# A change to a kernel

A Trainium2 kernel in raw Bass. Each change is traced through the code before it is run; then its result is given, and at the end why.

## The inputs

The reference program's inputs, by name, type and shape:

~~~text
x: float32 [3327, 256]
adj: float32 [3327, 3327]
L0_gnn_W1: float32 [256, 64]
L0_gnn_W2: float32 [64, 64]
L0_gnn_W3: float32 [256, 64]
L0_gnn_U1: float32 [2, 256, 256]
L0_gnn_U2: float32 [2, 256, 256]
L0_gnn_U3: float32 [2, 256, 256]
L0_gnn_gamma: float32 [256]
L0_gnn_beta: float32 [256]
L2_gnn_W: float32 [256]
L3_gnn_weight: float32 [256, 256]
L3_gnn_bias: float32 [256]
~~~

## The kernel

This version passes the check below. Parts that the changes do not touch are left out, as marked.

~~~python
from contextlib import ExitStack
import concourse.bass as bass
from concourse import mybir
F32, F16, I32 = mybir.dt.float32, mybir.dt.float16, mybir.dt.int32
ALU = mybir.AluOpType
ACT = mybir.ActivationFunctionType
AX = mybir.AxisListType
P = 128
N = 3327
T = (N + P - 1) // P
NP = T * P
D = 256
DK = 64
HALF = T // 2
CH = HALF * P
LC = 512
NLC = (NP + LC - 1) // LC
STEPS = 2
LN_EPS = 1e-5
P_NUC = 0.9
SCALE_A = 256.0
SCALE_P = 4096.0
SCALE_U = 64.0
T_LOW, T_HIGH = 2.5e-5, 1.1
BISECT = (7, 10)
SEG = 13
SEGW = NP // SEG
SORTED = 32
EXACT = 44
def graph_kernel(nc, x, adj_t, adj_n, W1, W2, W3, U1, U2, U3, gamma, beta, wl2, wl3, bias, out):
    ctx = ExitStack()
    with ctx:
        def sb(name, shape, dt=F32):
            return ctx.enter_context(nc.sbuf_tensor(name, shape, dt))
        def sem(name):
            return ctx.enter_context(nc.semaphore(name))
        def dram(name, shape, dt):
            return nc.dram_tensor(name, shape, dt, kind="Internal").ap()
        dx_h = dram("dx_h", [NP, D], F16)
        dx_l = dram("dx_l", [NP, D], F16)
        d_h = dram("d_h", [NP, D], F32)
        d_y = dram("d_y", [NP, D], F32)
        m0h = sb("m0h", [P, T, D + 2], F16)
        m0l = sb("m0l", [P, T, D], F16)
        wide = sb("wide", [P, 4 * T * D // 2])
        fbh = wide[:, 0:T * D].bitcast(F16).rearrange("p (t c) -> p t c", t=T)
        fbl = wide[:, T * D:2 * T * D].bitcast(F16).rearrange("p (t c) -> p t c", t=T)
# ... lines 48 to 55 left out
        xt_h = e[:, :].bitcast(F16).rearrange("p (d n) -> p d n", d=2)
        pb = sb("pb", [P, 2, NP], F16)
        xt_l = pb
        win = pb[:, :, :].rearrange("p s n -> p (s n)").bitcast(F32)
        mask = pb[:, 0, :].rearrange("p (b c) -> p b c", b=2)
        pt = sb("pt", [P, 2, T, P], F16)
# ... lines 62 to 64 left out
        dump = sb("dump", [P, NP], F16)
        u_h = sb("u_h", [P, 12, D], F16)
        u_l = sb("u_l", [P, 12, D], F16)
        ut_h = sb("ut_h", [P, 12, P], F16)
        ut_l = sb("ut_l", [P, 12, P], F16)
        r2h = sb("r2h", [P, 3 * D], F16)
        r2l = sb("r2l", [P, 3 * D], F16)
        stage = sb("stage", [P, 2, D + 2])
        wq_h = sb("wq_h", [P, 5, P], F16)
        wq_l = sb("wq_l", [P, 5, P], F16)
        w3_s = sb("w3_s", [P, 2, D])
        w3_h = sb("w3_h", [P, 2, D], F16)
        w3_l = sb("w3_l", [P, 2, D], F16)
        gam = sb("gam", [P, D])
        bet = sb("bet", [P, D])
        w2r = sb("w2r", [P, D])
        bia = sb("bia", [P, D])
        ident = sb("ident", [P, P], F16)
        colsum = sb("colsum", [P, T])
        rrs = sb("rrs", [P, T])
        rcs = sb("rcs", [P, T])
        dis = sb("dis", [P, T])
# ... lines 87 to 103 left out
        def psum(name, cols=LC):
            return ctx.enter_context(nc.psum_tensor(name, [P, cols], F32))
        lg = [psum(f"lg{i}") for i in range(3)]
        accs = [psum("acc0"), psum("acc1")]
        acc_p = psum("acc_p")
        acc_z = psum("acc_z")
        acc_x = psum("acc_x")
        sp_steps = sem("sp_steps")
        x_in, w_in, u_in = sem("x_in"), sem("w_in"), sem("u_in")
        consts_made = sem("consts_made")
        wq_hi, wq_split, u_hi, u_lo = sem("wq_hi"), sem("wq_split"), sem("u_hi"), sem("u_lo")
        var_ready, std_ready = sem("var_ready"), sem("std_ready")
        relu_ready, m0_hi, m0_lo = sem("relu_ready"), sem("m0_hi"), sem("m0_lo")
        h_out = sem("h_out")
        xt_in, m0_in = sem("xt_in"), sem("m0_in")
        prj_ready, prj_taken = sem("prj_ready"), sem("prj_taken")
        logit_ready, logit_taken = sem("logit_ready"), sem("logit_taken")
        negmax_ready, exp_done = sem("negmax_ready"), sem("exp_done")
        kept_ready, ph_done, pl_done = sem("kept_ready"), sem("ph_done"), sem("pl_done")
        pth_in, ptl_in = sem("pth_in"), sem("ptl_in")
        attn_ready, attn_taken = sem("attn_ready"), sem("attn_taken")
        a_in = [sem("a_in0"), sem("a_in1")]
        hi_done, lo_done, col_done = sem("hi_done"), sem("lo_done"), sem("col_done")
        chunk_used = sem("chunk_used")
        s_taken = sem("s_taken")
        fb_made = sem("fb_made")
        xa_out = sem("xa_out")
        h_in, y_made, y_out = sem("h_in"), sem("y_made"), sem("y_out")
        ut_in, z_ready = sem("ut_in"), sem("z_ready")
        cnt_taken, root_ready = sem("cnt_taken"), sem("root_ready")
        op_made, op_t = sem("op_made"), sem("op_t")
        g_ready, g_made = sem("g_ready"), sem("g_made")
        row_made, row_out = sem("row_made"), sem("row_out")
        def wait(eng, s, v):
            if not (isinstance(v, int) and v <= 0):
                eng.wait_ge(s, v)
        def dma_wait(sp, s, v):
            wait(sp, s, v)
            if not isinstance(v, int):
                sp.sem_inc(sp_steps, 1)
        def chunk(pass_no, i, b):
            return 2 * T * pass_no + 2 * i + b
        def rows(d, i):
            return d[bass.ts(i, P), :]
        def tiles(d):
            return d.rearrange("(t p) c -> p t c", p=P)
        wst = e[:, 0:5 * P]
        ust = pt[:, :, :, :].rearrange("p s t c -> p (s t c)").bitcast(F32)[:, 0:12 * D]
        block = ctx.enter_context(nc.Block())
        @block.sync
        def _(sp):
            def load_a(pass_no, i, b):
                g = chunk(pass_no, i, b)
                src = adj_n if pass_no == 4 else adj_t
                dma_wait(sp, hi_done, g - 1)
                dma_wait(sp, lo_done, g - 1)
                if pass_no == 0:
                    dma_wait(sp, col_done, g - 1)
                elif pass_no == 1 and isinstance(i, int) and i == 0:
                    dma_wait(sp, col_done, 2 * T)
                sp.dma_start(a32[:, b, :], src[i, :, b, :]).then_inc(a_in[b], 16)
# ... lines 165 to 180 left out
            for b in range(2):
                load_a(0, 0, b)
            dma_wait(sp, m0_lo, 1)
            sp.dma_start(tiles(d_h), xr).then_inc(h_out, 16)
            sp.dma_start(tiles(dx_h), m0h[:, :, 0:D]).then_inc(h_out, 16)
            sp.dma_start(tiles(dx_l), m0l[:, :, :]).then_inc(h_out, 16)
            dma_wait(sp, h_out, 48)
            dma_wait(sp, wq_split, 1)
            def transposed_operand():
                sp.dma_start_transpose(xt_h, dx_h).then_inc(xt_in, 16)
                sp.dma_start_transpose(xt_l[:, :, :], dx_l).then_inc(xt_in, 16)
            def transposed_weights(s, i):
                dma_wait(sp, ph_done, s * T + i + 1)
                dma_wait(sp, attn_ready, s * T + i)
                if s == 0 and isinstance(i, int) and i == 0:
                    dma_wait(sp, u_lo, 1)
                sp.dma_start_transpose(pt[:, 0, :, :], pb[:, 0, :]).then_inc(pth_in, 16)
                dma_wait(sp, pl_done, s * T + i + 1)
                sp.dma_start_transpose(pt[:, 1, :, :], pb[:, 1, :]).then_inc(ptl_in, 16)
            def attention_rows_out(i):
                dma_wait(sp, attn_taken, i + 1)
                sp.dma_start(rows(dx_h, i), r2h[:, 2 * D:3 * D]).then_inc(xa_out, 16)
                sp.dma_start(rows(dx_l, i), r2l[:, 2 * D:3 * D]).then_inc(xa_out, 16)
            def next_chunks(s, i):
                last = isinstance(i, int) and i == T - 1
                for b in range(2):
                    load_a(s + 1 if last else s, 0 if last else i + 1, b)
            transposed_operand()
            def step0(i):
                next_chunks(0, i)
                if not (isinstance(i, int) and i == 0):
                    attention_rows_out(i - 1)
                transposed_weights(0, i)
            step0(0)
            step0(1)
            with sp.Fori(2, T - 1) as i:
# ... lines 217 to 220 left out
            dma_wait(sp, chunk_used, 2 * T)
            sp.dma_start(m0h[:, :, 0:D], tiles(dx_h)).then_inc(m0_in, 16)
            sp.dma_start(m0l[:, :, :], tiles(dx_l)).then_inc(m0_in, 16)
            transposed_operand()
            def hidden_in(i):
                dma_wait(sp, y_made, i)
                sp.dma_start(stage[:, 0, 0:D], rows(d_h, i)).then_inc(h_in, 16)
            def operands_now(i):
                dma_wait(sp, attn_taken, T + i + 1)
                dma_wait(sp, s_taken, T + i + 1)
                sp.dma_start_transpose(ut_h[:, 6:12, :], r2h[:, :]).then_inc(ut_in, 16)
                sp.dma_start_transpose(ut_l[:, 6:12, :], r2l[:, :]).then_inc(ut_in, 16)
            def operands_before(i):
                dma_wait(sp, z_ready, i)
                sp.dma_start_transpose(ut_h[:, 0:4, :], fbh[:, i, :]).then_inc(ut_in, 16)
                sp.dma_start_transpose(ut_l[:, 0:4, :], fbl[:, i, :]).then_inc(ut_in, 16)
                sp.dma_start_transpose(ut_h[:, 4:6, :], m0h[:, i, 0:D]).then_inc(ut_in, 16)
                sp.dma_start_transpose(ut_l[:, 4:6, :], m0l[:, i, :]).then_inc(ut_in, 16)
            def y_rows_out(i):
                dma_wait(sp, y_made, i + 1)
                sp.dma_start(rows(d_y, i), stage[:, 1, 0:D]).then_inc(y_out, 16)
            def step1(i):
                next_chunks(1, i)
                if isinstance(i, int) and i == 0:
                    dma_wait(sp, fb_made, 1)
                    dma_wait(sp, m0_in, 32)
                    operands_before(i)
                    transposed_weights(1, i)
                    return
                hidden_in(i - 1)
                operands_now(i - 1)
                operands_before(i)
                transposed_weights(1, i)
                y_rows_out(i - 1)
            step1(0)
            step1(1)
            with sp.Fori(2, T - 1) as i:
                step1(i)
            step1(T - 1)
            hidden_in(T - 1)
            operands_now(T - 1)
            y_rows_out(T - 1)
            dma_wait(sp, y_out, 16 * T)
            sp.dma_start(xr, tiles(x)).then_inc(x_in, 16)
            sp.dma_start(yr, tiles(d_y)).then_inc(x_in, 16)
            def hidden_transposed(i):
                dma_wait(sp, op_made, T + i + 1)
                dma_wait(sp, g_ready, i)
                sp.dma_start_transpose(ut_h[:, 0:2, :], r2h[:, 0:D]).then_inc(op_t, 16)
                sp.dma_start_transpose(ut_l[:, 0:2, :], r2l[:, 0:D]).then_inc(op_t, 16)
            def result_out(i):
                dma_wait(sp, row_made, i + 1)
                sp.dma_start(rows(out, i), xr[:, i, :]).then_inc(row_out, 16)
            for pass_no in (2, 3, 4):
                def layer(i, pass_no=pass_no):
                    if not (pass_no == 4 and isinstance(i, int) and i == T - 1):
                        next_chunks(pass_no, i)
                    if not (isinstance(i, int) and i == 0):
                        if pass_no == 3:
                            hidden_transposed(i - 1)
                        if pass_no == 4:
                            result_out(i - 1)
                layer(0)
                layer(1)
                with sp.Fori(2, T - 1) as i:
                    layer(i)
                layer(T - 1)
                if pass_no == 3:
                    hidden_transposed(T - 1)
            result_out(T - 1)
            dma_wait(sp, row_out, 16 * T)
        @block.gpsimd
        def _(pool):
            pool.memset(ident[:, :], 0.0)
            pool.memset(m0h[:, :, D:D + 2], 1.0)
            pool.memset(ones[:, :], 1.0)
            pool.memset(flag[:, :], 0.0)
            pool.memset(pen[:, :], 0.0)
            pool.memset(eps[:, :], LN_EPS)
            pool.drain()
            pool.affine_select(out=ident[:, :], in_=ident[:, :], compare_op=ALU.not_equal, fill=SCALE_A,
                               base=0, pattern=[[-1, P]], channel_multiplier=1).then_inc(consts_made, 1)
            pool.wait_ge(h_out, 48)
            pool.memset(csum, 0.0)
            pool.drain()
            with pool.Fori(0, T) as i:
                for b in range(2):
                    half = slice(b * HALF, (b + 1) * HALF)
                    pool.wait_ge(a_in[b], 16 * (i + 1))
                    pool.tensor_tensor(csum[:, half, :], csum[:, half, :],
                                       a32[:, b, :].rearrange("p (t c) -> p t c", t=HALF),
                                       ALU.add).then_inc(col_done, 1)
        @block.scalar
        def _(act):
            def split_hi(pass_no, i, b):
                act.wait_ge(a_in[b], 16 * (T * pass_no + i + 1))
                wait(act, chunk_used, chunk(pass_no, i, b) - 1)
                act.activation(a_h[:, b, :], a32[:, b, :], ACT.Copy, scale=SCALE_A).then_inc(hi_done, 1)
            def roots(n):
                act.wait_ge(var_ready, n)
                act.activation(rstd[:, :], mean[:, :, 1], ACT.Sqrt, bias=eps[:, 0:1]).then_inc(std_ready, 1)
            def operand_hi(n, src):
                act.wait_ge(relu_ready, n)
                act.activation(m0h[:, :, 0:D], src, ACT.Copy).then_inc(m0_hi, 1)
            act.wait_ge(w_in, 16 * 13)
            act.activation(wq_h[:, :, :].rearrange("p a c -> p (a c)"), wst, ACT.Copy, scale=SCALE_U)
            act.activation(w3_h[:, :, :], w3_s[:, :, :], ACT.Copy, scale=SCALE_U).then_inc(wq_hi, 1)
            act.wait_ge(consts_made, 1)
            roots(1)
            operand_hi(1, xr)
            act.wait_ge(u_in, 16 * 6)
            act.activation(u_h[:, :, :].rearrange("p a c -> p (a c)"), ust, ACT.Copy, scale=SCALE_U).then_inc(u_hi, 1)
            for s in range(STEPS):
                def scores(i, s=s):
                    for b in range(2):
                        split_hi(s, i, b)
                    act.wait_ge(negmax_ready, s * T + i + 1)
                    act.activation(e[:, 0:N], e[:, 0:N], ACT.Exp, bias=col["negmax"],
                                   accum_out=col["Z"]).then_inc(exp_done, 1)
                    act.wait_ge(kept_ready, s * T + i + 1)
                    act.activation(pb[:, 0, :], e[:, :], ACT.Copy, scale=SCALE_P).then_inc(ph_done, 1)
                scores(0)
                with act.Fori(1, T) as i:
                    scores(i)
            roots(2)
            roots(3)
            operand_hi(2, yr)
            act.wait_ge(var_ready, 4)
            act.activation(dis[:, :], rcs[:, :], ACT.Sqrt).then_inc(std_ready, 1)
            for pass_no in (2, 3, 4):
                def root(i, pass_no=pass_no):
                    if pass_no == 2:
                        act.wait_ge(cnt_taken, i + 1)
                        act.activation(col["cnt"], stage[:, 1, D:D + 1], ACT.Sqrt).then_inc(root_ready, 1)
                    if pass_no < 4:
                        act.wait_ge(var_ready, 4 + T * (pass_no - 2) + i + 1)
                        act.activation(rstd[:, 0:1], mean[:, 0, 1:2], ACT.Sqrt, bias=eps[:, 0:1]).then_inc(std_ready, 1)
                for b in range(2):
                    split_hi(pass_no, 0, b)
                with act.Fori(1, T) as i:
                    for b in range(2):
                        split_hi(pass_no, i, b)
                    root(i - 1)
                root(T - 1)
        @block.vector
        def _(v):
            def ts(*a, **k):
                return v.tensor_scalar(*a, **k)
            def split_lo(pass_no, i, b):
                g = chunk(pass_no, i, b)
                v.wait_ge(hi_done, g + 1)
                v.scalar_tensor_tensor(a_l[:, b, :], a32[:, b, :], SCALE_A, a_h[:, b, :],
                                       ALU.mult, ALU.subtract).then_inc(lo_done, 1)
# ... lines 374 to 398 left out
            v.wait_ge(m0_hi, 1)
            v.tensor_tensor(m0l[:, :, :], xr, m0h[:, :, 0:D], ALU.subtract).then_inc(m0_lo, 1)
            v.wait_ge(u_hi, 1)
            v.scalar_tensor_tensor(u_l[:, :, :].rearrange("p a c -> p (a c)"), ust, SCALE_U,
                                   u_h[:, :, :].rearrange("p a c -> p (a c)"), ALU.mult, ALU.subtract).then_inc(u_lo, 1)
            v.wait_ge(h_out, 48)
            def projections(s):
                qh, ql = dump[0:DK, 0:LC], dump[0:DK, LC:2 * LC]
                for c in range(NLC):
                    w = min(LC, NP - c * LC)
                    cols = slice(c * LC, c * LC + w)
                    n = 3 * (NLC * s + c)
                    v.wait_ge(prj_ready, n + 1)
                    ts(k_h[:, cols], acc_x[:, 0:w], 1 / SCALE_U, None, ALU.mult)
                    v.drain()
                    v.scalar_tensor_tensor(k_l[:, cols], acc_x[:, 0:w], 1 / SCALE_U, k_h[:, cols],
                                           ALU.mult, ALU.subtract).then_inc(prj_taken, 1)
                    v.wait_ge(prj_ready, n + 2)
                    ts(qh[:, 0:w], acc_z[0:DK, 0:w], 1 / SCALE_U, None, ALU.mult)
                    v.drain()
                    v.scalar_tensor_tensor(ql[:, 0:w], acc_z[0:DK, 0:w], 1 / SCALE_U, qh[:, 0:w],
                                           ALU.mult, ALU.subtract).then_inc(prj_taken, 1)
                    v.wait_ge(prj_ready, n + 3)
                    ts(q_s[:, cols], acc_p[:, 0:w], 1 / SCALE_U, None, ALU.mult)
                    v.drain()
                    v.scalar_tensor_tensor(q_s[DK:P, cols], acc_p[DK:P, 0:w], 1 / SCALE_U, q_s[DK:P, cols],
                                           ALU.mult, ALU.subtract).then_inc(prj_taken, 1)
            def take_logits(s, i):
# ... lines 427 to 434 left out
                v.drain()
                ts(col["negmax"], col["negmax"], -1.0, None, ALU.mult).then_inc(negmax_ready, 1)
            def mass_above(t, name="F"):
                v.scalar_tensor_tensor(dump[:, 0:N], e[:, 0:N], t, e[:, 0:N], ALU.is_gt, ALU.mult,
                                       accum_out=col[name])
                v.drain()
            def find_threshold(s, i):
                ratio = [(T_HIGH / T_LOW) ** (0.5 ** (k + 1)) for k in range(BISECT[s])]
                ts(col["c"], col["Z"], P_NUC, None, ALU.mult)
                v.memset(col["mid"], T_LOW * ratio[0])
                v.drain()
                for k in range(BISECT[s]):
                    mass_above(col["mid"])
                    if k < BISECT[s] - 1:
                        up, down = ratio[k + 1], ratio[k + 1] / ratio[k]
                    else:
                        up, down = ratio[k] * (1 + 4e-6), 1 + 4e-6
                    ts(col["g"], col["F"], col["c"], up - down, ALU.is_ge, ALU.mult)
                    v.drain()
                    v.scalar_tensor_tensor(col["mid"], col["g"], down, col["mid"], ALU.add, ALU.mult)
                    v.drain()
                wait(v, pth_in, 16 * (s * T + i))
                wait(v, ptl_in, 16 * (s * T + i))
                v.scalar_tensor_tensor(win[:, 0:NP], e[:, :], col["mid"], e[:, :], ALU.is_le, ALU.mult,
                                       accum_out=col["gl"])
                v.drain()
# ... lines 461 to 541 left out
            def weights_lo(s, i):
                v.wait_ge(ph_done, s * T + i + 1)
                v.scalar_tensor_tensor(pb[:, 1, :], e[:, :], SCALE_P, pb[:, 0, :],
                                       ALU.mult, ALU.subtract).then_inc(pl_done, 1)
            def take_s(s, i):
                v.drain()
                v.wait_ge(chunk_used, chunk(s, i, 1) + 1)
                acc = accs[0]
                if s == 0:
                    one = bass.ds(i, 1)
                    ts(col["deg"], acc[:, D:D + 1], SCALE_A * 1e-12, None, ALU.max)
                    v.drain()
                    v.reciprocal(rrs[:, one], col["deg"])
                    v.drain()
                    ts(fbh[:, i, 0:D], acc[:, 0:D], rrs[:, one], None, ALU.mult)
                    v.drain()
                    v.scalar_tensor_tensor(fbl[:, i, 0:D], acc[:, 0:D], rrs[:, one], fbh[:, i, 0:D],
                                           ALU.mult, ALU.subtract).then_inc(s_taken, 1)
                else:
                    one = bass.ds(i, 1)
                    wait(v, ut_in, 96 * i)
                    ts(r2h[:, 0:D], acc[:, 0:D], rrs[:, one], None, ALU.mult)
                    ts(r2h[:, D:2 * D], acc[:, D:2 * D], rcs[:, one], None, ALU.mult)
                    v.drain()
                    v.scalar_tensor_tensor(r2l[:, 0:D], acc[:, 0:D], rrs[:, one], r2h[:, 0:D],
                                           ALU.mult, ALU.subtract)
                    v.scalar_tensor_tensor(r2l[:, D:2 * D], acc[:, D:2 * D], rcs[:, one], r2h[:, D:2 * D],
                                           ALU.mult, ALU.subtract).then_inc(s_taken, 1)
            def norm_factor():
                v.drain()
                ts(col["rz"], col["Zk"], SCALE_P, None, ALU.mult)
                v.drain()
                v.reciprocal(col["rz"], col["rz"])
                v.drain()
            def take_attention(s, i):
                v.wait_ge(attn_ready, s * T + i + 1)
                if s == 0:
                    wait(v, xa_out, 32 * i)
                ts(r2h[:, 2 * D:3 * D], acc_p[:, 0:D], col["rz"], None, ALU.mult)
                v.drain()
                v.scalar_tensor_tensor(r2l[:, 2 * D:3 * D], acc_p[:, 0:D], col["rz"], r2h[:, 2 * D:3 * D],
                                       ALU.mult, ALU.subtract).then_inc(attn_taken, 1)
                v.drain()
            def take_z(i):
                v.drain()
                v.wait_ge(z_ready, i + 1)
                v.wait_ge(h_in, 16 * (i + 1))
                wait(v, y_out, 16 * i)
                v.scalar_tensor_tensor(stage[:, 1, 0:D], acc_z[:, 0:D], 1 / SCALE_U, stage[:, 0, 0:D],
                                       ALU.mult, ALU.add).then_inc(y_made, 1)
            for s in range(STEPS):
# ... lines 593 to 619 left out
                def head(i, s=s):
                    take_logits(s, i)
                    for b in range(2):
                        split_lo(s, i, b)
                    v.drain()
                    v.wait_ge(exp_done, s * T + i + 1)
                def tail(i, s=s):
                    weights_lo(s, i)
                    take_s(s, i)
                head(0)
                find_threshold(s, 0)
                tail(0)
                norm_factor()
                def tile(i, s=s):
                    head(i)
                    take_attention(s, i - 1)
                    find_threshold(s, i)
                    weights_lo(s, i)
                    if s == 1:
                        take_z(i - 1)
                    take_s(s, i)
                    norm_factor()
# ... lines 642 to 664 left out
            for pass_no in (2, 3, 4):
# ... lines 666 to 684 left out
                def finish(i, pass_no=pass_no):
# ... lines 686 to 716 left out
                    if pass_no == 2:
# ... lines 718 to 722 left out
                        v.tensor_tensor(m1[:, 1, i, :], stage[:, 1, 0:D], m1[:, 0, i, :],
                                        ALU.subtract).then_inc(op_made, 1)
                    else:
                        wait(v, op_t, 32 * i)
                        ts(r2h[:, 0:D], stage[:, 1, 0:D], 0.0, None, ALU.max)
                        v.drain()
                        v.scalar_tensor_tensor(r2l[:, 0:D], stage[:, 1, 0:D], 0.0, r2h[:, 0:D],
                                               ALU.max, ALU.subtract).then_inc(op_made, 1)
                def weighted(i):
                    v.drain()
                    v.wait_ge(g_ready, i + 1)
                    ts(stage[:, 1, 0:D], acc_x[:, 0:D], dis[:, bass.ds(i, 1)], 1 / SCALE_U, ALU.mult, ALU.mult)
                    v.drain()
# ... lines 736 to 739 left out
                def layer(i, pass_no=pass_no):
                    chunk_lo(i, 0)
                    take(i - 1)
                    chunk_lo(i, 1)
                    if pass_no == 3 and not (isinstance(i, int) and i < 2):
                        weighted(i - 2)
                    finish(i - 1)
# ... lines 747 to 758 left out
        def _(pe):
            mm = pe.matmul
            def three(out, wh, wl, mh, ml, start, stop):
                mm(out, wh, mh, start=start, stop=False)
                mm(out, wh, ml, start=False, stop=False)
                return mm(out, wl, mh, start=False, stop=stop)
            def projections(s):
                pe.wait_ge(xt_in, 32 * (s + 1))
                pe.wait_ge(wq_split, 1)
                for c in range(NLC):
                    w = min(LC, NP - c * LC)
                    cols = slice(c * LC, c * LC + w)
                    n = 3 * (NLC * s + c)
                    wait(pe, prj_taken, n)
                    for d in range(2):
                        last = three(acc_x[:, 0:w], wq_h[:, 2 + d, :], wq_l[:, 2 + d, :], xt_h[:, d, cols],
                                     xt_l[:, d, cols], d == 0, d == 1)
                    last.then_inc(prj_ready, 1)
                    for d in range(2):
                        last = three(acc_z[0:DK, 0:w], wq_h[:, d, 0:DK], wq_l[:, d, 0:DK], xt_h[:, d, cols],
                                     xt_l[:, d, cols], d == 0, d == 1)
                    last.then_inc(prj_ready, 1)
                    pe.wait_ge(prj_taken, n + 2)
                    three(acc_p[:, 0:w], wq_h[0:DK, 4, :], wq_l[0:DK, 4, :], dump[0:DK, 0:w],
                          dump[0:DK, LC:LC + w], True, True).then_inc(prj_ready, 1)
            def logits(s, i):
                for c in range(NLC):
                    w = min(LC, N - c * LC)
                    n = NLC * (s * T + i) + c
                    if c < 3:
                        wait(pe, logit_taken, NLC * (s * T + i))
                    else:
                        pe.wait_ge(logit_taken, n - 2)
                    mm(lg[c % 3][:, 0:w], q_s[:, bass.ts(i, P)], k_h[:, c * LC:c * LC + w], start=True, stop=False)
                    mm(lg[c % 3][:, 0:w], q_s[:, bass.ts(i, P)], k_l[:, c * LC:c * LC + w], start=False,
                       stop=True).then_inc(logit_ready, 1)
            def attention(s, i):
                pe.wait_ge(pth_in, 16 * (s * T + i + 1))
                pe.wait_ge(ptl_in, 16 * (s * T + i + 1))
                wait(pe, attn_taken, s * T + i)
                for kt in range(T):
                    last = three(acc_p[:, 0:D], pt[:, 0, kt, :], pt[:, 1, kt, :], m0h[:, kt, 0:D], m0l[:, kt, :],
                                 kt == 0, kt == T - 1)
                last.then_inc(attn_ready, 1)
            def adjacency(pass_no, i):
                wait(pe, s_taken, T * pass_no + i)
                acc = accs[0]
                if pass_no == 0:
# ... lines 807 to 811 left out
                for b in range(2):
# ... lines 813 to 815 left out
                    for k in range(HALF):
# ... lines 817 to 831 left out
                        if pass_no == 2:
                            wm = mask[:, b, k * P:(k + 1) * P]
                            mm(accs[1][:, 0:width], wm, mh, start=(kt == 0), stop=False)
                            last = mm(accs[1][:, 0:D], wm, ml, start=False, stop=final)
                    last.then_inc(chunk_used, 1)
            def u_products(i):
                pe.wait_ge(ut_in, 96 * (i + 1))
                wait(pe, y_made, i)
                for d in range(12):
                    last = three(acc_z[:, 0:D], ut_h[:, d, :], ut_l[:, d, :], u_h[:, d, :], u_l[:, d, :],
                                 d == 0, d == 11)
                last.then_inc(z_ready, 1)
            pe.wait_ge(consts_made, 1)
            for s in range(STEPS):
                projections(s)
                pe.wait_ge(prj_taken, 3 * NLC * (s + 1))
                if s == 0:
                    pe.wait_ge(m0_lo, 1)
                    pe.wait_ge(u_lo, 1)
                else:
# ... lines 852 to 855 left out
                def tile(i, s=s):
                    logits(s, i)
                    attention(s, i - 1)
                    adjacency(s, i)
                    if s == 1:
                        u_products(i - 1)
# ... lines 862 to 865 left out
                if s == 1:
                    u_products(T - 1)
            def weight_product(i):
                pe.wait_ge(op_t, 32 * (i + 1))
                wait(pe, g_made, i)
                for d in range(2):
                    last = three(acc_x[:, 0:D], ut_h[:, d, :], ut_l[:, d, :], w3_h[:, d, :], w3_l[:, d, :],
                                 d == 0, d == 1)
                last.then_inc(g_ready, 1)
            for pass_no in (2, 3, 4):
                if pass_no == 2:
                    pe.wait_ge(m0_lo, 2)
                if pass_no == 3:
                    pe.wait_ge(op_made, T)
                if pass_no == 4:
                    pe.wait_ge(g_made, T)
# ... lines 882 to 893 left out
_INS = ["x", "adj_t", "adj_n", "W1", "W2", "W3", "U1", "U2", "U3", "gamma", "beta", "wl2", "wl3", "bias"]
def kernel(**inputs):
# ... lines 896 to 915 left out
    args = [nc.dram_tensor(n, arrays[n].shape, F32, kind="ExternalInput").ap() for n in _INS]
    out = nc.dram_tensor("out", (NP, D), F32, kind="ExternalOutput").ap()
# ... lines 918 to 921 left out
~~~

## The check

Each version is built for the chip and then run in the instruction-level simulator with its race detector on. The run must end, and the outputs must be finite and agree with the reference within bounds. A version can fail by a data race, a semaphore race, a deadlock, NaN or inf, wrong values, a read of memory that it has not written, or a refusal by the build. The simulator fills memory that was never written with NaN and refuses most reads of bytes that still belong to an earlier tile.

## Change 1, to the kernel above

~~~diff
--- before.py
+++ after.py
@@ -65,14 +65,13 @@
         dump = sb("dump", [P, NP], F16)
         u_h = sb("u_h", [P, 12, D], F16)
         u_l = sb("u_l", [P, 12, D], F16)
-        ut_h = sb("ut_h", [P, 12, P], F16)
-        ut_l = sb("ut_l", [P, 12, P], F16)
-        r2h = sb("r2h", [P, 3 * D], F16)
-        r2l = sb("r2l", [P, 3 * D], F16)
+        ut = sb("ut", [P, 3, 2, 4, P], F16)
+        r6h = sb("r6h", [P, 6 * D], F16)
+        r6l = sb("r6l", [P, 6 * D], F16)
+        r2h, r2l = r6h[:, 3 * D:6 * D], r6l[:, 3 * D:6 * D]
         stage = sb("stage", [P, 2, D + 2])
         wq_h = sb("wq_h", [P, 5, P], F16)
         wq_l = sb("wq_l", [P, 5, P], F16)
-        w3_s = sb("w3_s", [P, 2, D])
         w3_h = sb("w3_h", [P, 2, D], F16)
         w3_l = sb("w3_l", [P, 2, D], F16)
         gam = sb("gam", [P, D])
@@ -80,6 +79,7 @@
         w2r = sb("w2r", [P, D])
         bia = sb("bia", [P, D])
         ident = sb("ident", [P, P], F16)
+        unit = sb("unit", [P, P], F16)
         colsum = sb("colsum", [P, T])
         rrs = sb("rrs", [P, T])
         rcs = sb("rcs", [P, T])
@@ -108,6 +108,7 @@
         acc_p = psum("acc_p")
         acc_z = psum("acc_z")
         acc_x = psum("acc_x")
+        tp = [accs[1][:, :].bitcast(F16), acc_x[:, :].bitcast(F16)]
         sp_steps = sem("sp_steps")
         x_in, w_in, u_in = sem("x_in"), sem("w_in"), sem("u_in")
         consts_made = sem("consts_made")
@@ -115,12 +116,14 @@
         var_ready, std_ready = sem("var_ready"), sem("std_ready")
         relu_ready, m0_hi, m0_lo = sem("relu_ready"), sem("m0_hi"), sem("m0_lo")
         h_out = sem("h_out")
-        xt_in, m0_in = sem("xt_in"), sem("m0_in")
+        m0_in = sem("m0_in")
+        xt_ready, xt_hi, xt_lo = sem("xt_ready"), sem("xt_hi"), sem("xt_lo")
+        tp_ready, tp_taken = sem("tp_ready"), sem("tp_taken")
+        pt_made = sem("pt_made")
         prj_ready, prj_taken = sem("prj_ready"), sem("prj_taken")
         logit_ready, logit_taken = sem("logit_ready"), sem("logit_taken")
         negmax_ready, exp_done = sem("negmax_ready"), sem("exp_done")
         kept_ready, ph_done, pl_done = sem("kept_ready"), sem("ph_done"), sem("pl_done")
-        pth_in, ptl_in = sem("pth_in"), sem("ptl_in")
         attn_ready, attn_taken = sem("attn_ready"), sem("attn_taken")
         a_in = [sem("a_in0"), sem("a_in1")]
         hi_done, lo_done, col_done = sem("hi_done"), sem("lo_done"), sem("col_done")
@@ -129,9 +132,9 @@
         fb_made = sem("fb_made")
         xa_out = sem("xa_out")
         h_in, y_made, y_out = sem("h_in"), sem("y_made"), sem("y_out")
-        ut_in, z_ready = sem("ut_in"), sem("z_ready")
+        r6_in, z_ready = sem("r6_in"), sem("z_ready")
         cnt_taken, root_ready = sem("cnt_taken"), sem("root_ready")
-        op_made, op_t = sem("op_made"), sem("op_t")
+        op_made = sem("op_made")
         g_ready, g_made = sem("g_ready"), sem("g_made")
         row_made, row_out = sem("row_made"), sem("row_out")
         def wait(eng, s, v):
@@ -143,11 +146,19 @@
                 sp.sem_inc(sp_steps, 1)
         def chunk(pass_no, i, b):
             return 2 * T * pass_no + 2 * i + b
+        PG = (2 * T + 7) // 8
+        UG = 3
+        def group(s, i, g, operands=False):
+            if s == 0:
+                return PG * i + g
+            return PG * T + (PG + UG) * i + (PG if operands else 0) + g
+        LAST_GROUP = PG * T + (PG + UG) * T
         def rows(d, i):
             return d[bass.ts(i, P), :]
         def tiles(d):
             return d.rearrange("(t p) c -> p t c", p=P)
         wst = e[:, 0:5 * P]
+        w3_s = dump[:, 0:4 * D].bitcast(F32).rearrange("p (d c) -> p d c", d=2)
         ust = pt[:, :, :, :].rearrange("p s t c -> p (s t c)").bitcast(F32)[:, 0:12 * D]
         block = ctx.enter_context(nc.Block())
         @block.sync
@@ -185,18 +196,6 @@
             sp.dma_start(tiles(dx_h), m0h[:, :, 0:D]).then_inc(h_out, 16)
             sp.dma_start(tiles(dx_l), m0l[:, :, :]).then_inc(h_out, 16)
             dma_wait(sp, h_out, 48)
-            dma_wait(sp, wq_split, 1)
-            def transposed_operand():
-                sp.dma_start_transpose(xt_h, dx_h).then_inc(xt_in, 16)
-                sp.dma_start_transpose(xt_l[:, :, :], dx_l).then_inc(xt_in, 16)
-            def transposed_weights(s, i):
-                dma_wait(sp, ph_done, s * T + i + 1)
-                dma_wait(sp, attn_ready, s * T + i)
-                if s == 0 and isinstance(i, int) and i == 0:
-                    dma_wait(sp, u_lo, 1)
-                sp.dma_start_transpose(pt[:, 0, :, :], pb[:, 0, :]).then_inc(pth_in, 16)
-                dma_wait(sp, pl_done, s * T + i + 1)
-                sp.dma_start_transpose(pt[:, 1, :, :], pb[:, 1, :]).then_inc(ptl_in, 16)
             def attention_rows_out(i):
                 dma_wait(sp, attn_taken, i + 1)
                 sp.dma_start(rows(dx_h, i), r2h[:, 2 * D:3 * D]).then_inc(xa_out, 16)
@@ -205,12 +204,10 @@
                 last = isinstance(i, int) and i == T - 1
                 for b in range(2):
                     load_a(s + 1 if last else s, 0 if last else i + 1, b)
-            transposed_operand()
             def step0(i):
                 next_chunks(0, i)
                 if not (isinstance(i, int) and i == 0):
                     attention_rows_out(i - 1)
-                transposed_weights(0, i)
             step0(0)
             step0(1)
             with sp.Fori(2, T - 1) as i:
@@ -221,21 +218,15 @@
             dma_wait(sp, chunk_used, 2 * T)
             sp.dma_start(m0h[:, :, 0:D], tiles(dx_h)).then_inc(m0_in, 16)
             sp.dma_start(m0l[:, :, :], tiles(dx_l)).then_inc(m0_in, 16)
-            transposed_operand()
             def hidden_in(i):
                 dma_wait(sp, y_made, i)
                 sp.dma_start(stage[:, 0, 0:D], rows(d_h, i)).then_inc(h_in, 16)
-            def operands_now(i):
-                dma_wait(sp, attn_taken, T + i + 1)
-                dma_wait(sp, s_taken, T + i + 1)
-                sp.dma_start_transpose(ut_h[:, 6:12, :], r2h[:, :]).then_inc(ut_in, 16)
-                sp.dma_start_transpose(ut_l[:, 6:12, :], r2l[:, :]).then_inc(ut_in, 16)
             def operands_before(i):
                 dma_wait(sp, z_ready, i)
-                sp.dma_start_transpose(ut_h[:, 0:4, :], fbh[:, i, :]).then_inc(ut_in, 16)
-                sp.dma_start_transpose(ut_l[:, 0:4, :], fbl[:, i, :]).then_inc(ut_in, 16)
-                sp.dma_start_transpose(ut_h[:, 4:6, :], m0h[:, i, 0:D]).then_inc(ut_in, 16)
-                sp.dma_start_transpose(ut_l[:, 4:6, :], m0l[:, i, :]).then_inc(ut_in, 16)
+                sp.dma_start(r6h[:, 0:2 * D], fbh[:, i, :]).then_inc(r6_in, 16)
+                sp.dma_start(r6l[:, 0:2 * D], fbl[:, i, :]).then_inc(r6_in, 16)
+                sp.dma_start(r6h[:, 2 * D:3 * D], m0h[:, i, 0:D]).then_inc(r6_in, 16)
+                sp.dma_start(r6l[:, 2 * D:3 * D], m0l[:, i, :]).then_inc(r6_in, 16)
             def y_rows_out(i):
                 dma_wait(sp, y_made, i + 1)
                 sp.dma_start(rows(d_y, i), stage[:, 1, 0:D]).then_inc(y_out, 16)
@@ -245,12 +236,9 @@
                     dma_wait(sp, fb_made, 1)
                     dma_wait(sp, m0_in, 32)
                     operands_before(i)
-                    transposed_weights(1, i)
                     return
                 hidden_in(i - 1)
-                operands_now(i - 1)
                 operands_before(i)
-                transposed_weights(1, i)
                 y_rows_out(i - 1)
             step1(0)
             step1(1)
@@ -258,16 +246,10 @@
                 step1(i)
             step1(T - 1)
             hidden_in(T - 1)
-            operands_now(T - 1)
             y_rows_out(T - 1)
             dma_wait(sp, y_out, 16 * T)
             sp.dma_start(xr, tiles(x)).then_inc(x_in, 16)
             sp.dma_start(yr, tiles(d_y)).then_inc(x_in, 16)
-            def hidden_transposed(i):
-                dma_wait(sp, op_made, T + i + 1)
-                dma_wait(sp, g_ready, i)
-                sp.dma_start_transpose(ut_h[:, 0:2, :], r2h[:, 0:D]).then_inc(op_t, 16)
-                sp.dma_start_transpose(ut_l[:, 0:2, :], r2l[:, 0:D]).then_inc(op_t, 16)
             def result_out(i):
                 dma_wait(sp, row_made, i + 1)
                 sp.dma_start(rows(out, i), xr[:, i, :]).then_inc(row_out, 16)
@@ -276,8 +258,6 @@
                     if not (pass_no == 4 and isinstance(i, int) and i == T - 1):
                         next_chunks(pass_no, i)
                     if not (isinstance(i, int) and i == 0):
-                        if pass_no == 3:
-                            hidden_transposed(i - 1)
                         if pass_no == 4:
                             result_out(i - 1)
                 layer(0)
@@ -285,19 +265,20 @@
                 with sp.Fori(2, T - 1) as i:
                     layer(i)
                 layer(T - 1)
-                if pass_no == 3:
-                    hidden_transposed(T - 1)
             result_out(T - 1)
             dma_wait(sp, row_out, 16 * T)
         @block.gpsimd
         def _(pool):
             pool.memset(ident[:, :], 0.0)
+            pool.memset(unit[:, :], 0.0)
             pool.memset(m0h[:, :, D:D + 2], 1.0)
             pool.memset(ones[:, :], 1.0)
             pool.memset(flag[:, :], 0.0)
             pool.memset(pen[:, :], 0.0)
             pool.memset(eps[:, :], LN_EPS)
             pool.drain()
+            pool.affine_select(out=unit[:, :], in_=unit[:, :], compare_op=ALU.not_equal, fill=1.0,
+                               base=0, pattern=[[-1, P]], channel_multiplier=1)
             pool.affine_select(out=ident[:, :], in_=ident[:, :], compare_op=ALU.not_equal, fill=SCALE_A,
                                base=0, pattern=[[-1, P]], channel_multiplier=1).then_inc(consts_made, 1)
             pool.wait_ge(h_out, 48)
@@ -330,18 +311,53 @@
             operand_hi(1, xr)
             act.wait_ge(u_in, 16 * 6)
             act.activation(u_h[:, :, :].rearrange("p a c -> p (a c)"), ust, ACT.Copy, scale=SCALE_U).then_inc(u_hi, 1)
+            def take_group(n, dst, width=8 * P):
+                act.wait_ge(tp_ready, n[0] + 1)
+                act.activation(dst, tp[n[1] % 2][:, 0:width], ACT.Copy).then_inc(tp_taken, 1)
+            def take_weights(s, i):
+                wait(act, attn_ready, s * T + i)
+                flat = pt[:, :, :, :].rearrange("p s t c -> p (s t c)")
+                for g in range(PG):
+                    w = min(8 * P, 2 * NP - g * 8 * P)
+                    take_group((group(s, i, g), g), flat[:, g * 8 * P:g * 8 * P + w], w)
+                act.drain().then_inc(pt_made, 1)
+            def take_operands(i):
+                wait(act, z_ready, i)
+                for g in range(UG):
+                    take_group((group(1, i, g, True), g), ut[:, g, :, :, :].rearrange("p s b c -> p (s b c)"))
+            def take_xt(s):
+                if s == 0:
+                    act.wait_ge(wq_split, 1)
+                with act.Fori(0, HALF) as j:
+                    for b in range(2):
+                        t = 2 * j + b
+                        act.wait_ge(xt_ready, T * s + t + 1)
+                        act.activation(xt_h[:, :, bass.ts(t, P)],
+                                       accs[b][:, 0:2 * P].rearrange("p (d c) -> p d c", d=2),
+                                       ACT.Copy).then_inc(xt_hi, 1)
             for s in range(STEPS):
+                take_xt(s)
+                if s == 0:
+                    act.wait_ge(u_lo, 1)
                 def scores(i, s=s):
                     for b in range(2):
                         split_hi(s, i, b)
                     act.wait_ge(negmax_ready, s * T + i + 1)
                     act.activation(e[:, 0:N], e[:, 0:N], ACT.Exp, bias=col["negmax"],
                                    accum_out=col["Z"]).then_inc(exp_done, 1)
+                    if not (isinstance(i, int) and i == 0):
+                        take_weights(s, i - 1)
+                        if s == 1:
+                            take_operands(i - 1)
                     act.wait_ge(kept_ready, s * T + i + 1)
                     act.activation(pb[:, 0, :], e[:, :], ACT.Copy, scale=SCALE_P).then_inc(ph_done, 1)
                 scores(0)
-                with act.Fori(1, T) as i:
+                scores(1)
+                with act.Fori(2, T) as i:
                     scores(i)
+                take_weights(s, T - 1)
+                if s == 1:
+                    take_operands(T - 1)
             roots(2)
             roots(3)
             operand_hi(2, yr)
@@ -355,13 +371,25 @@
                     if pass_no < 4:
                         act.wait_ge(var_ready, 4 + T * (pass_no - 2) + i + 1)
                         act.activation(rstd[:, 0:1], mean[:, 0, 1:2], ACT.Sqrt, bias=eps[:, 0:1]).then_inc(std_ready, 1)
+                def take_hidden(i):
+                    wait(act, g_ready, i)
+                    take_group((LAST_GROUP + i, 0), ut[:, 0, 0, :, :].rearrange("p b c -> p (b c)"), 4 * P)
+                def layer(i, pass_no=pass_no):
+                    split_hi(pass_no, i, 0)
+                    if pass_no == 3 and not (isinstance(i, int) and i < 2):
+                        take_hidden(i - 2)
+                    split_hi(pass_no, i, 1)
+                    root(i - 1)
                 for b in range(2):
                     split_hi(pass_no, 0, b)
-                with act.Fori(1, T) as i:
-                    for b in range(2):
-                        split_hi(pass_no, i, b)
-                    root(i - 1)
+                layer(1)
+                layer(2)
+                with act.Fori(3, T) as i:
+                    layer(i)
                 root(T - 1)
+                if pass_no == 3:
+                    take_hidden(T - 2)
+                    take_hidden(T - 1)
         @block.vector
         def _(v):
             def ts(*a, **k):
@@ -404,6 +432,14 @@
             v.wait_ge(h_out, 48)
             def projections(s):
                 qh, ql = dump[0:DK, 0:LC], dump[0:DK, LC:2 * LC]
+                if s == 1:
+                    v.wait_ge(pt_made, T)
+                with v.Fori(0, HALF) as j:
+                    for b in range(2):
+                        t = 2 * j + b
+                        v.wait_ge(xt_ready, T * s + t + 1)
+                        v.tensor_copy(xt_l[:, :, bass.ts(t, P)],
+                                      accs[b][:, 2 * P:4 * P].rearrange("p (d c) -> p d c", d=2)).then_inc(xt_lo, 1)
                 for c in range(NLC):
                     w = min(LC, NP - c * LC)
                     cols = slice(c * LC, c * LC + w)
@@ -438,13 +474,15 @@
                 v.scalar_tensor_tensor(dump[:, 0:N], e[:, 0:N], t, e[:, 0:N], ALU.is_gt, ALU.mult,
                                        accum_out=col[name])
                 v.drain()
-            def find_threshold(s, i):
+            def find_threshold(s, i, midway=lambda: None):
                 ratio = [(T_HIGH / T_LOW) ** (0.5 ** (k + 1)) for k in range(BISECT[s])]
                 ts(col["c"], col["Z"], P_NUC, None, ALU.mult)
                 v.memset(col["mid"], T_LOW * ratio[0])
                 v.drain()
                 for k in range(BISECT[s]):
                     mass_above(col["mid"])
+                    if k == BISECT[s] // 2:
+                        midway()
                     if k < BISECT[s] - 1:
                         up, down = ratio[k + 1], ratio[k + 1] / ratio[k]
                     else:
@@ -453,8 +491,7 @@
                     v.drain()
                     v.scalar_tensor_tensor(col["mid"], col["g"], down, col["mid"], ALU.add, ALU.mult)
                     v.drain()
-                wait(v, pth_in, 16 * (s * T + i))
-                wait(v, ptl_in, 16 * (s * T + i))
+                wait(v, pt_made, s * T + i)
                 v.scalar_tensor_tensor(win[:, 0:NP], e[:, :], col["mid"], e[:, :], ALU.is_le, ALU.mult,
                                        accum_out=col["gl"])
                 v.drain()
@@ -559,7 +596,7 @@
                                            ALU.mult, ALU.subtract).then_inc(s_taken, 1)
                 else:
                     one = bass.ds(i, 1)
-                    wait(v, ut_in, 96 * i)
+                    wait(v, z_ready, i)
                     ts(r2h[:, 0:D], acc[:, 0:D], rrs[:, one], None, ALU.mult)
                     ts(r2h[:, D:2 * D], acc[:, D:2 * D], rcs[:, one], None, ALU.mult)
                     v.drain()
@@ -623,17 +660,14 @@
                         split_lo(s, i, b)
                     v.drain()
                     v.wait_ge(exp_done, s * T + i + 1)
-                def tail(i, s=s):
-                    weights_lo(s, i)
-                    take_s(s, i)
                 head(0)
                 find_threshold(s, 0)
-                tail(0)
+                weights_lo(s, 0)
+                take_s(s, 0)
                 norm_factor()
                 def tile(i, s=s):
                     head(i)
-                    take_attention(s, i - 1)
-                    find_threshold(s, i)
+                    find_threshold(s, i, lambda: take_attention(s, i - 1))
                     weights_lo(s, i)
                     if s == 1:
                         take_z(i - 1)
@@ -723,7 +757,7 @@
                         v.tensor_tensor(m1[:, 1, i, :], stage[:, 1, 0:D], m1[:, 0, i, :],
                                         ALU.subtract).then_inc(op_made, 1)
                     else:
-                        wait(v, op_t, 32 * i)
+                        wait(v, tp_ready, LAST_GROUP + i)
                         ts(r2h[:, 0:D], stage[:, 1, 0:D], 0.0, None, ALU.max)
                         v.drain()
                         v.scalar_tensor_tensor(r2l[:, 0:D], stage[:, 1, 0:D], 0.0, r2h[:, 0:D],
@@ -763,8 +797,26 @@
                 mm(out, wh, ml, start=False, stop=False)
                 return mm(out, wl, mh, start=False, stop=stop)
             def projections(s):
-                pe.wait_ge(xt_in, 32 * (s + 1))
-                pe.wait_ge(wq_split, 1)
+                if s == 0:
+                    pe.wait_ge(m0_lo, 1)
+                else:
+                    pe.wait_ge(m0_in, 32)
+                def transposed(t, b):
+                    wait(pe, xt_hi, T * s + t - 1)
+                    wait(pe, xt_lo, T * s + t - 1)
+                    for n, src in enumerate((m0h, m0l)):
+                        for d in range(2):
+                            at = (2 * n + d) * P
+                            last = mm(accs[b][:, at:at + P], src[:, t, d * P:(d + 1) * P], unit[:, :],
+                                      start=True, stop=True)
+                    last.then_inc(xt_ready, 1)
+                transposed(0, 0)
+                transposed(1, 1)
+                with pe.Fori(1, HALF) as j:
+                    for b in range(2):
+                        transposed(2 * j + b, b)
+                pe.wait_ge(xt_hi, T * (s + 1))
+                pe.wait_ge(xt_lo, T * (s + 1))
                 for c in range(NLC):
                     w = min(LC, NP - c * LC)
                     cols = slice(c * LC, c * LC + w)
@@ -792,9 +844,18 @@
                     mm(lg[c % 3][:, 0:w], q_s[:, bass.ts(i, P)], k_h[:, c * LC:c * LC + w], start=True, stop=False)
                     mm(lg[c % 3][:, 0:w], q_s[:, bass.ts(i, P)], k_l[:, c * LC:c * LC + w], start=False,
                        stop=True).then_inc(logit_ready, 1)
+            def start_group(n, place):
+                wait(pe, tp_taken, n - (1 if place > 0 else 0))
             def attention(s, i):
-                pe.wait_ge(pth_in, 16 * (s * T + i + 1))
-                pe.wait_ge(ptl_in, 16 * (s * T + i + 1))
+                pe.wait_ge(ph_done, s * T + i + 1)
+                pe.wait_ge(pl_done, s * T + i + 1)
+                for g in range(PG):
+                    start_group(group(s, i, g), g)
+                    for j in range(8 * g, min(8 * g + 8, 2 * T)):
+                        last = pe.transpose(tp[g % 2][:, (j % 8) * P:(j % 8 + 1) * P],
+                                            pb[:, j // T, (j % T) * P:(j % T + 1) * P], unit[:, :])
+                    last.then_inc(tp_ready, 1)
+                pe.wait_ge(pt_made, s * T + i + 1)
                 wait(pe, attn_taken, s * T + i)
                 for kt in range(T):
                     last = three(acc_p[:, 0:D], pt[:, 0, kt, :], pt[:, 1, kt, :], m0h[:, kt, 0:D], m0l[:, kt, :],
@@ -835,11 +896,20 @@
                             last = mm(accs[1][:, 0:D], wm, ml, start=False, stop=final)
                     last.then_inc(chunk_used, 1)
             def u_products(i):
-                pe.wait_ge(ut_in, 96 * (i + 1))
+                pe.wait_ge(r6_in, 64 * (i + 1))
+                pe.wait_ge(attn_taken, T + i + 1)
+                for g in range(UG):
+                    start_group(group(1, i, g, True), g)
+                    for n, src in enumerate((r6h, r6l)):
+                        for j in range(4):
+                            last = pe.transpose(tp[g % 2][:, (4 * n + j) * P:(4 * n + j + 1) * P],
+                                                src[:, (4 * g + j) * P:(4 * g + j + 1) * P], unit[:, :])
+                    last.then_inc(tp_ready, 1)
+                pe.wait_ge(tp_taken, group(1, i, UG, True))
                 wait(pe, y_made, i)
                 for d in range(12):
-                    last = three(acc_z[:, 0:D], ut_h[:, d, :], ut_l[:, d, :], u_h[:, d, :], u_l[:, d, :],
-                                 d == 0, d == 11)
+                    last = three(acc_z[:, 0:D], ut[:, d // 4, 0, d % 4, :], ut[:, d // 4, 1, d % 4, :], u_h[:, d, :],
+                                 u_l[:, d, :], d == 0, d == 11)
                 last.then_inc(z_ready, 1)
             pe.wait_ge(consts_made, 1)
             for s in range(STEPS):
@@ -866,10 +936,17 @@
                 if s == 1:
                     u_products(T - 1)
             def weight_product(i):
-                pe.wait_ge(op_t, 32 * (i + 1))
+                pe.wait_ge(op_made, T + i + 1)
+                start_group(LAST_GROUP + i, 0)
+                for n, src in enumerate((r2h, r2l)):
+                    for j in range(2):
+                        last = pe.transpose(tp[0][:, (2 * n + j) * P:(2 * n + j + 1) * P],
+                                            src[:, j * P:(j + 1) * P], unit[:, :])
+                last.then_inc(tp_ready, 1)
+                pe.wait_ge(tp_taken, LAST_GROUP + i + 1)
                 wait(pe, g_made, i)
                 for d in range(2):
-                    last = three(acc_x[:, 0:D], ut_h[:, d, :], ut_l[:, d, :], w3_h[:, d, :], w3_l[:, d, :],
+                    last = three(acc_x[:, 0:D], ut[:, 0, 0, d, :], ut[:, 0, 0, 2 + d, :], w3_h[:, d, :], w3_l[:, d, :],
                                  d == 0, d == 1)
                 last.then_inc(g_ready, 1)
             for pass_no in (2, 3, 4):
~~~

### Trace

1. The diff in order.
- SBUF: `ut_h`, `ut_l`, `r2h`, `r2l` become `ut` and `r6h`/`r6l`, with `r2h` as columns 3D:6D. `w3_s` moves into `dump`, and `unit` is new.
- PSUM: `tp` is an F16 view of `accs[1]` and `acc_x`.
- Semaphores: `xt_in`, `pth_in`, `ptl_in`, `ut_in`, `op_t` go. `xt_ready`, `xt_hi`, `xt_lo`, `tp_ready`, `tp_taken`, `pt_made`, `r6_in` come.
- Group numbering is added, with `PG`, `UG`, `LAST_GROUP`.
- SP: all DMA transposes are removed, and `operands_before` copies rows into `r6h`/`r6l`.
- Pool builds `unit`.
- ACT gains `take_group`, `take_weights`, `take_operands`, `take_xt`, `take_hidden`.
- DVE copies `xt_l` from PSUM, `take_attention` runs midway in the bisection, and waits are replaced.
- PE: transposes appear in `projections`, `attention`, `u_products`, `weight_product`.

2. Numbers: N=3327, T=26, NP=3328, HALF=13. PG=(52+7)//8=7, UG=3, LAST_GROUP=182+260=442. `ut` is 6144 bytes, the same as the two old tiles. `r6h`+`r6l` add 3072, `unit` adds 256, and `w3_s` frees 2048: net +1280 bytes per partition. Some allocations are left out, so the total cannot be formed.

3. `unit` is zeroed, drained, then filled by `affine_select` without its own increment. The next `affine_select` carries `consts_made`. Each Q7 core runs its share in order, so the second instruction's completion on every core covers the first. PE has `wait_ge(consts_made, 1)` before the first projection.

4. `w3_s = dump[:, 0:4 * D].bitcast(F32)` has 512 fp32 values, fitting (2, 256). ACT reads it before `wq_hi`. The DVE split is in left-out lines; projections write `dump` later on DVE. An earlier use of `dump` by statistics cannot be judged.

5. Are the transposes legal? `tp` is 1024 F16 columns, one 2 KiB bank. Input, `unit` and output are F16, and each output is 128 contiguous elements from an even start, so the paired writes land properly. Group 6 of the weights covers j=48..51, with width min(1024, 6656-6144)=512. Flat index j*128 matches `pt`'s (s, t, c). For `ut`, `[:, g, s, b]` takes four high then four low blocks, matching d//4 and d%4. All shapes agree.

6. Ring reuse of `tp`: for place g>0 PE waits `tp_taken >= n-1`, so groups through n-2 are taken, the last user of that bank among them. With seven groups, group 6 and the next group 0 both use `tp[0]`; place 0 waits `tp_taken >= n`. First trip s=0, i=0: waits 0, 0, 1, 2. Last operands in s=1, i=25, g=2: n=182+250+7+2=441, wait 440. PE writes one bank while ACT reads the other. The rotation holds.

7. Does overwriting `pb` race with PE transposes? DVE waits `pt_made >= s*T+i` before `win`. ACT raises that on a drain after all seven takes, each of which waited `tp_ready`. Thus `pb` of tile i-1 has been read. `pt` is rewritten only after `attn_ready >= s*T+i`, meaning the previous attention ended. The initial `ust` in `pt` is protected by `act.wait_ge(u_lo, 1)`.

8. Is there a cycle at s=1, i=1? PE runs logits(1), then attention(0) transposes; ACT has done exp(1) and takes them, so `pt_made` reaches 27. PE ends attention(0). DVE takes it midway, raising `attn_taken` to 27. PE runs adjacency(1), whose ACT and DVE splits are already issued, then u_products(0) with `r6_in` 64 from SP's step1(0). ACT takes three groups, then waits for `kept_ready`, which DVE can raise because its only wait is `pt_made` 27. DVE then reaches take_z(0). No cycle in these parts.

9. The removed `s_taken` wait before u_products(i): adjacency(1,i+1) waits `s_taken >= T+i+1`, and `attn_taken` also follows take_s through DVE drains. `r6h` is reloaded only after `z_ready >= i`. `r2h` is rewritten after `z_ready`. These are ordered.

10. Projection transposes, quoted. PE writes four 128-column fp32 blocks to `accs[b]`: `m0h` results at columns 0:256, `m0l` results at 256:512, then increments `xt_ready` once. The bank is exactly 2 KiB. At s=1 `m0_in` 32 follows SP's wait for attention rows as far as printed, and DVE's take_s comes before that attention take; SP lines 217 to 220 are left out. For t=2, PE waits `xt_hi >= 1` and `xt_lo >= 1`, so reuse against PE is ordered; at t=25 it waits for 24 of each.

11. Who reads the bank between? ACT: `act.wait_ge(xt_ready, T * s + t + 1)` then `activation(... accs[b][:, 0:2 * P] ...)`. DVE: `v.wait_ge(xt_ready, T * s + t + 1)` then `tensor_copy(..., accs[b][:, 2 * P:4 * P] ...)`. Both are released by the same increment. For t=0 both wait for 1 and both read `accs[0]`, all partitions. Does any line put one behind the other? ACT never waits `xt_lo`, and DVE never waits `xt_hi`; only PE waits both, after the reads. A stagger by buffers does not help: both walk t=0, 1, 2 in step.

12. Do disjoint columns save it? The Trainium skill's PSUM page says two different engines on one bank and one 32-partition quadrant at once collide, a ScalarE read against a VectorE read included, also at disjoint columns. The chip reports an error and readers mostly get wrong data. The columns are in one 2 KiB bank, and all four quadrants are touched by both. So this is an unordered bank conflict, at t=0 of step 0 and at each of 26 tiles per step.

13. Is either engine held elsewhere at t=0? ACT enters after `u_hi` and `wq_split`; DVE enters after `u_lo` and `h_out` 48. PE's transposes need `consts_made` and `m0_lo` only. Those differences may move the start of t=0, but from t=2 PE's release brings both together again.

14. Pass 3: `take_hidden(i-2)` stands before `split_hi(i,1)`. If PE issued weight_product(i-2) only after adjacency(i), that would be a cycle; PE's order is in left-out lines 882 to 893, so it is not charged. `tp_ready >= 442+i` protects `r2h` properly. Users of `accs[1]` in pass 2 are finished by `op_made` T.

15. Weighing: rings, shapes, operand reuse and the printed waits close. The remaining fault is the concurrent ACT and DVE reading of one `accs[b]` bank, met in the first projection, before any result. Some doubt remains over whether a read against a read is reported. The forecast is a PSUM bank conflict, caught as a race.

Verdict before the run: it fails with a data race (chance of passing: 38 in 100).

### Result

The version failed with a data race.

~~~text
PsumBankConflict: PSUM bank conflict (core 0): DVE READ(acc0) and the earlier Activation READ(acc0) both use PSUM bank 3, partitions 0-31, and nothing orders them: the earlier instruction is Activation instruction #6 and engine DVE is only synchronized with Activation instructions through #5.
Prior Instruction I-522 : ACT Activation out=[dt.float16@e_set:R[Activation_tmp_520][[6656, 128], [3328, 2], [1, 128]]] in=[dt.float32@acc0_set:[[512, 128], [1, 256]], 0, 1, 0] func=ActivationFunctionType.Copy  update:S[xt_hi]++1
Current Instruction I-1065 : DVE TensorCopy out=[dt.float16@pb_set:R[DVE_tmp_1070][[6656, 128], [3328, 2], [1, 128]]] in=[dt.float32@acc0_set+256:[[512, 128], [1, 256]]]  update:S[xt_lo]++1
~~~

## Trying a fix

Steps 11 and 12 found this fault. I-522, the Activation, and I-1065, the DVE TensorCopy at `acc0_set+256`, are the t=0 pair in `acc0`, released alike by `xt_ready`. A repair can place DVE's read behind ACT's completed read, which `xt_hi` counts; no other printed pair has this slip.

~~~diff
--- before.py
+++ after.py
@@ -438,5 +438,5 @@
                     for b in range(2):
                         t = 2 * j + b
-                        v.wait_ge(xt_ready, T * s + t + 1)
+                        v.wait_ge(xt_hi, T * s + t + 1)
                         v.tensor_copy(xt_l[:, :, bass.ts(t, P)],
                                       accs[b][:, 2 * P:4 * P].rearrange("p (d c) -> p d c", d=2)).then_inc(xt_lo, 1)
~~~

ACT raises `xt_hi` once per `t`, after its own `xt_ready` wait, so count `T * s + t + 1` puts DVE behind both PE's write and ACT's read. ACT's next read of that bank follows PE's wait for `xt_lo`, and ACT never waits for DVE within one `t`, so no cycle arises. No space is added. The main risk is a hidden later fault, likely in pass 3, where the order of `weight_product` against `take_hidden` rests on left-out lines. Chance of passing: 82 in 100.

The patched version deadlocked.

~~~text
DeadlockException: Deadlock detected!
simulate(): machine quiescent with 7 timeline(s) still parked — deadlock:
  Core 0: ACT waits for DVE, DVE waits for PE, PE waits for ACT.
  The program has branches, so an instruction said to be still to come may never run.
  Core 0: ACT is stuck at I-942 (Activation, kernel.py:373): var_ready (Sem109) is 55 and must be >= 56. DVE I-3392 (Drain, just before kernel.py:747) would add 1, but comes 10 instructions after I-3382, where DVE is stuck.
  Core 0: DVE is stuck at I-3382 (TensorScalarPtr, kernel.py:396): g_ready (Sem150) is 24 and must be >= 25. PE I-6376 (Matmult, kernel.py:798) would add 1, but comes 6 instructions after I-6370, where PE is stuck; 1 more instruction would add to it.
[cut]
~~~

### A second try, on top of the first

The bank conflict is gone, and a deadlock that it hid now shows in the tail of pass 3. ACT needs `var_ready` at 4 + 26 + 25 + 1 = 56, so it stands in `root(T - 1)`. DVE needs `g_ready` at 25, which is `weighted(24)`, and only ten instructions later can it raise `var_ready`. PE's line is cut, but I-6370 lies six instructions before the increment, which are the six matmuls of `weight_product(24)`; its likely wait is `tp_taken` at 442 + 25. ACT gives that count in `take_hidden(T - 2)`, which the change put behind `root(T - 1)`. A repair can move `take_hidden(T - 2)` in front of that root. `take_hidden(T - 1)` must stay behind it, since its operand comes from the row that the root finishes. Inside `layer` the order is already right.

~~~diff
--- before.py
+++ after.py
@@ -387,7 +387,8 @@
                 with act.Fori(3, T) as i:
                     layer(i)
+                if pass_no == 3:
+                    take_hidden(T - 2)
                 root(T - 1)
                 if pass_no == 3:
-                    take_hidden(T - 2)
                     take_hidden(T - 1)
         @block.vector
~~~

`take_hidden(24)` needs `g_ready` at 24, already reached, and the transposes of row 24, which need only `op_made` from the row that `root(24)` served. It then frees PE, `weighted(24)` and `root(25)` in turn, and `take_hidden(25)` follows. Order on ACT alone changes, so no count or space moves. The first 24 rows of pass 3 already ran; pass 4 and the final values have not been seen, which leaves a small risk. Chance of passing: 90 in 100.

The patched version passed the check.

The run confirms both repairs together; it was not on a chip. The patch cures the fault: `xt_hi` orders the two reads of one bank. It gives up their overlap within one `t`. Moving the `m0l` blocks to a bank that is free at that point would also do. The transposes of row 24 do not need only `op_made`: `start_group` also waits for `tp_taken` at 466, already given by `take_hidden(23)`. That PE stood at `tp_taken` 467 is inferred, since its line of the message is cut and the tails of PE and DVE are in left-out lines; the passing run bears it out.

## Why change 1 failed

Two engines may not use one PSUM bank and 32-partition quadrant without an order between them, reads and disjoint columns included. The rule comes from the message and from the Trainium skill's PSUM page. Before the change, DMA transposes wrote `xt_h` and `xt_l` straight to SBUF, so no engine read PSUM for them.

The second rule: an engine runs its stream in order, so an instruction that releases another engine may not stand behind a wait which that release must lead to. Before the change, SP made the transposes of pass 3, and ACT's `root(T - 1)` held back nothing that its own wait needed.

A chip is exposed to the first fault too: by that page, overlapping ScalarE and VectorE reads raise `PSUM_COLLISION` and mostly return wrong data. Whether they overlap in a given execution depends on timing (not run).

The trace in hindsight. The forecast was right. Steps 10 to 12 decided it.

Step 13 is false in "PE's release brings both together again". With two banks, PE's write for t=2 needs only t=0 read by both, so ACT may read t=2 while DVE reads t=1. Step 11's "both walk t=0, 1, 2 in step" fails likewise. The lack of order stands, but an actual overlap at every tile is not shown.

The message settles step 15's doubt over two reads. The patched version keeps `take_hidden(i - 2)` before the second `split_hi` and passed, so step 14's possible cycle is absent. Steps 14 and 15 did not look at the end of pass 3, and step 15's "the printed waits close" is too broad: the deadlock of the first try was there. It was in the failing version as well, where the bank conflict stopped the run before it. Steps 4, 8, 10 and 14 touched left-out lines.

To carry over. When a change lets ScalarE and VectorE each take part of a TensorE result, check that the two parts lie in different PSUM banks or quadrants, or that a wait orders the two reads. A shared ready semaphore and disjoint columns do not do it. When a loop body gains a step that lags by rows, trace its tail separately, since the order there is written out anew.
